# A change to a kernel

A Trainium2 kernel in raw Bass. Each change is traced through the code before it is run; then its result is given, and at the end why.

## The inputs

From the reference program:

~~~python
kernel_name = 'mk_flamingo_gated_d1_seqx_r2_96e7a1'
_drawn_inputs = setup_inputs
def setup_inputs(seed: int=0):
    np.random.seed(seed)
    _w = jnp.asarray
    def _rec_inputs():
        import jax
        import jax.numpy as jnp
        _rk = jax.random.key(seed)
        x = -7.109e-05 + 0.9999 * jax.random.normal(jax.random.fold_in(_rk, 1), (4, 1024, 2048), jnp.float32)
        _lenS = 1024 - jax.random.randint(jax.random.fold_in(_rk, 7), (4,), 0, max(1, 1024 // 4) + 1, jnp.int32)
        _lenS2 = 64 - jax.random.randint(jax.random.fold_in(_rk, 8), (4,), 0, max(1, 64 // 4) + 1, jnp.int32)
        _ctx_4096P = jax.random.normal(jax.random.fold_in(_rk, 11), (4, 16, 2048), jnp.float32)
        _ctx_4096c = jax.random.dirichlet(jax.random.fold_in(_rk, 511), 0.3 * jnp.ones((16,), jnp.float32), (4, 64))
        _ctx_4096t = jnp.einsum('bsk,bkd->bsd', _ctx_4096c, _ctx_4096P)
        _ctx_4096t = _ctx_4096t * jax.lax.rsqrt(jnp.mean(jnp.square(_ctx_4096t)) + 1e-12) * 0.953939
        ctx_4096 = -0.00010331 + 0.999899 * (_ctx_4096t + 0.3 * jax.random.normal(jax.random.fold_in(_rk, 611), (4, 64, 2048), jnp.float32))
        _g = jax.random.normal(jax.random.fold_in(_rk, 9001), (2, 1), jnp.float32)
        _g = jnp.sign(_g) * jnp.maximum(jnp.abs(_g), 1.0) + (_g == 0) * 1.0
        g_xattn = _g[0]
        g_ffn = _g[1]
        return (x, ctx_4096, g_xattn, g_ffn)
    x, ctx_4096, g_xattn, g_ffn = _rec_inputs()
    def _L0_xattn_setup():
        import jax, jax.numpy as jnp
        import numpy as np
        key = jax.random.key(seed)
        k1, k2 = jax.random.split(key)
        B, Lq, Lk, D = (16, 512, 1024, 2048)
        query = jax.random.normal(k1, (B, Lq, D), dtype=jnp.float32)
        key_t = jax.random.normal(k2, (B, Lk, D), dtype=jnp.float32)
        return {'query': query, 'key': key_t}
    _L0_xattn_all = _L0_xattn_setup()
    _L0_xattn_in = {k: v for k, v in _L0_xattn_all.items() if k in ()}
    del _L0_xattn_all
    def _L0_ffn_setup():
        import jax, jax.numpy as jnp
        import numpy as np
        def binarize_weight(W):
            alpha = jnp.mean(jnp.abs(W), axis=tuple(range(1, W.ndim)), keepdims=True)
            return alpha * jnp.sign(W)
        key = jax.random.key(seed)
        k1, k2, k3 = jax.random.split(key, 3)
        B, S, D_IN, D_OUT = (4, 1024, 2048, 2048)
        x = jax.random.normal(k1, (B, S, D_IN), dtype=jnp.float32)
        weight_real = jax.random.normal(k2, (D_OUT, D_IN), dtype=jnp.float32)
        bias = jax.random.normal(k3, (D_OUT,), dtype=jnp.float32)
        return {'x': x, 'weight_real': weight_real, 'bias': bias}
    _L0_ffn_all = _L0_ffn_setup()
    _L0_ffn_in = {k: v for k, v in _L0_ffn_all.items() if k in ('weight_real', 'bias')}
    del _L0_ffn_all
    return {'x': x, 'ctx_4096': ctx_4096, 'g_xattn': g_xattn, 'g_ffn': g_ffn, 'L0_ffn_weight_real': _L0_ffn_in['weight_real'], 'L0_ffn_bias': _L0_ffn_in['bias']}
def setup_inputs(seed=0):
    import zlib
    import numpy as np
    out = dict(_drawn_inputs(seed))
    spreads = {}
    factors = {}
    for name, (base, spread) in spreads.items():
        noise = np.random.default_rng([zlib.crc32(name.encode()), seed]).standard_normal(out[name].shape)
        drawn = base * np.exp(spread * noise) if base else spread * noise
        out[name] = jnp.asarray(drawn.astype(out[name].dtype))
    for name, factor in factors.items():
        out[name] = (out[name] * factor).astype(out[name].dtype)
    return out
~~~

## The kernel

This version passes the check below. Parts that the changes do not touch are left out, as marked.

~~~python
import concourse.bass as bass
from concourse import mybir
from contextlib import ExitStack
P = 128
BANK = 512
GROUP = BANK // P
LN_SCALE = 2.0 ** 10
PROB_SCALE = 2.0 ** 14
KEY_TOP = 2.0 ** 14
EPS = 1e-5
def flamingo_gated_kernel(
    nc: bass.Bass,
    x: bass.AP,
    ctx_keys: bass.AP,
    g_xattn: bass.AP,
    g_ffn: bass.AP,
    weight: bass.AP,
    bias: bass.AP,
    out: bass.AP,
):
    F32, F16, I32 = mybir.dt.float32, mybir.dt.float16, mybir.dt.int32
    ALU = mybir.AluOpType
    ACT = mybir.ActivationFunctionType
    X = mybir.AxisListType.X
    NB, S, D = x.shape
    NKEY = ctx_keys.shape[1]
    DO = weight.shape[0]
    NT = NB * S // P
    ND = D // P
    NC = D // BANK
    NG = ND // GROUP
    Q = P // 4
    NW = DO // P
    TILES_PER_BATCH = S // P
    RX, RW, RB = 4, 4, 3
    STEPS = 4
    FIRST = 3
    LOOPS = (NT - 5 - FIRST) // STEPS
    BLOCKS = 16
    assert NKEY * 2 == P and D == DO and NC == 4 and NG == 4 and NB == 4
    assert TILES_PER_BATCH == 2 * STEPS and NT == FIRST + STEPS * LOOPS + 5
    x_t = x.rearrange("b (t p) d -> (b t) p d", p=P)
    x_q = x.rearrange("b (t i c) (a n) -> (b t) a i c n", c=4, i=Q, a=4)
    out_t = out.rearrange("b (t p) d -> (b t) p d", p=P)
    ctx_t = ctx_keys.rearrange("(i b) k (a h n) -> i h (b k) a n", b=2, a=4, h=2)
    w_t = weight.rearrange("(t p) (a h n) -> t h p a n", p=P, a=4, h=2)
    SCORES_AT, PT_AT, C_AT, SPREAD_AT = 2, 4, {6: 0, 7: 1, 8: 2, 9: 3}, 8
    LATE_SCORES_AT, LATE_PT_AT, LATE_C_AT, LATE_SPREAD_AT = 9, 11, {12: 0, 13: 1, 14: 2, 15: 3}, 14
    LATE_FIRST_SPREAD_AT = 5
    PAIR_BLOCKS = 32
    PAIR_ORDER = [(0, 0), (0, 1), (1, 0), (1, 1), (0, 2), (1, 2), (0, 3), (1, 3)]
    PAIR_STATS = {9: 2, 15: 3}
    PAIR_PLACE = {10: 2, 16: 3}
    PAIR_SPREAD = {11: 2, 20: 3}
    PAIR_TURN = {13: 2, 22: 3}
    PAIR_SPLIT = {14: 2, 23: 3}
    PAIR_SCORES = {16: 2, 25: 3}
    PAIR_PT = {18: 2, 27: 3}
    PAIR_C = {19: (2, 0), 20: (2, 1), 21: (2, 2), 22: (2, 3), 28: (3, 0), 29: (3, 1), 30: (3, 2), 31: (3, 3)}
    PAIR_ALPHA = {1: 0, 5: 1, 17: 2, 25: 3}
    BEFORE_W = 20
    PAIR_W_COUNT = [3] * 4 + [1] * 4 + [2, 1] * 4 + [2] * 8 + [0] * 8
    PAIR_KEYS = {4: (0,), 5: (1,), 6: (2,), 7: (3,)}
    CHUNK_GROUPS = NG * GROUP
    setup_order = [("keys", n) for n in range(NG)] + [("w", m) for m in range(BEFORE_W)]
    pair_w = [range(BEFORE_W + sum(PAIR_W_COUNT[:k]), BEFORE_W + sum(PAIR_W_COUNT[:k + 1])) for k in range(PAIR_BLOCKS)]
    for k in range(PAIR_BLOCKS):
        setup_order += [("w", m) for m in pair_w[k]] + [("keys", NG + g) for g in PAIR_KEYS.get(k, ())]
        if k in PAIR_ALPHA:
            setup_order += [("alpha", PAIR_ALPHA[k])]
    def seq_y(t, n):
        return PAIR_ORDER.index((t, n)) if isinstance(t, int) and t < 2 else t * 4 + n
    with ExitStack() as ctx:
        def sb(name, shape, dt=F32):
            return ctx.enter_context(nc.sbuf_tensor(name, shape, dt))
        def psum(name, shape):
            return ctx.enter_context(nc.psum_tensor(name, shape, F32))
        def sem(name):
            return ctx.enter_context(nc.semaphore(name))
        kt_dram = nc.dram_tensor("kt_dram", [NB - 1, P, ND * P], F16, kind="Internal").ap()
        kd_dram = nc.dram_tensor("kd_dram", [NB - 1, NKEY, 2 * D], F16, kind="Internal").ap()
        wsign = sb("wsign", [P, ND, DO], F16)
        alpha_b = sb("alpha_b", [P, DO])
        bias_b = sb("bias_b", [P, DO])
        kt_cur = sb("kt_cur", [P, ND, P], F16)
        kd_cur = sb("kd_cur", [P, 2, D], F16)
        xr = sb("xr", [P, RX, D])
        x1t = sb("x1t", [P, 2, 2, D], F16)
        qt = sb("qt", [P, 2, D], F16)
        xs1 = sb("xs1", [P, D])
        xn1 = sb("xn1", [P, D])
        xn2 = sb("xn2", [P, D])
        xs2 = sb("xs2", [P, D])
        factors = sb("factors", [P, 2, 4])
        spread = sb("spread", [P, 2, 4])
        same_i = sb("same_i", [P, P])
        own_c = sb("own_c", [P, 4])
        ytmp = sb("ytmp", [P, 2, BANK])
        wstage = sb("wstage", [P, RW, D // 2])
        kts = [b.bitcast(F16).rearrange("p (b a k) -> p b a k", b=2, a=ND) for b in (xn2[:, :], xr[:, 2, :])]
        khl = [x1t[:, 0], xn1[:, :].bitcast(F16).rearrange("p (a n) -> p a n", a=2)]
        ident = sb("ident", [P, P])
        ident16 = sb("ident16", [P, P], F16)
        ones = sb("ones", [P, P])
        alpha_in = sb("alpha_in", [P, GROUP, P])
        abs_sum = sb("abs_sum", [P, 2 * NW])
        logits = sb("logits", [P, NKEY])
        ex = sb("ex", [P, NKEY])
        prob = sb("prob", [P, 2, NKEY], F16)
        pt = sb("pt", [P, P], F16)
        st1 = sb("st1", [P, NC, 6])
        st2 = sb("st2", [P, NC, 6])
        mv1 = sb("mv1", [P, 2])
        mv2 = sb("mv2", [P, 2])
        ve1 = sb("ve1", [P, 1])
        ve2 = sb("ve2", [P, 1])
        r1 = sb("r1", [P, 1])
        r2 = sb("r2", [P, 1])
        mr1 = sb("mr1", [P, 1])
        mr2 = sb("mr2", [P, 1])
        nm1 = sb("nm1", [P, 1])
        nm2 = sb("nm2", [P, 1])
        neg_half = sb("neg_half", [P, 1])
        eps = sb("eps", [P, 1])
        zero = sb("zero", [P, 1])
        row_max = sb("row_max", [P, 1])
        neg_max = sb("neg_max", [P, 1])
        sum_ex = sb("sum_ex", [P, 1])
        rec_ex = sb("rec_ex", [P, 1])
        coef = sb("coef", [P, 1])
        kmax2 = sb("kmax2", [P, 2])
        kmax = sb("kmax", [P, 1])
        kmax_all = sb("kmax_all", [P, 1])
        kpow = sb("kpow", [P, 1])
        kinv = sb("kinv", [P, 1])
        kscale = sb("kscale", [P, 1])
        lscale = sb("lscale", [P, 1])
        neg_lscale = sb("neg_lscale", [P, 1])
        gates = sb("gates", [P, 2])
        tanh_g = sb("tanh_g", [P, 2])
        gx = sb("gx", [P, 1])
        gy = sb("gy", [P, 1])
        y_ps = psum("y_ps", [P, 2, BANK])
        c_ps = psum("c_ps", [P, 2, BANK])
        s_ps = psum("s_ps", [P, BANK])
        setup_ps = psum("setup_ps", [P, RB, BANK])
        pt_ps = s_ps[:, 2 * P:2 * P + P // 2].bitcast(F16)
        consts_in = sem("consts_in")
# ... lines 149 to 201 left out
        rec_set = sem("rec_set")
        coef_set = sem("coef_set")
        prob_high = sem("prob_high")
        prob_set = sem("prob_set")
        pt_full = sem("pt_full")
        pt_set = sem("pt_set")
        c_ready = sem("c_ready")
        x1_set = sem("x1_set")
        stats2 = sem("stats2")
        mv2_set = sem("mv2_set")
        ve2_set = sem("ve2_set")
        r2_set = sem("r2_set")
        mr2_set = sem("mr2_set")
        nm2_set = sem("nm2_set")
        xn2_set = sem("xn2_set")
        turned2 = sem("turned2")
        x1b_set = sem("x1b_set")
        x1_high = sem("x1_high")
        x1t_set = sem("x1t_set")
        y_ready = sem("y_ready")
        y_scaled = sem("y_scaled")
        y_added = sem("y_added")
        def chunk(n):
            return slice(n * BANK, (n + 1) * BANK)
        def columns(row, h):
            return row.rearrange("p (a h n) -> p h a n", a=4, h=2)[:, h]
        def laid_out(slot, h):
            return xr[:, slot, D // 2 * h:D // 2 * (h + 1)].rearrange("p (a n) -> p a n", a=4)
        def move_to_quadrants(queue, dst, src, moved):
            for a in range(4):
                queue.dma_start(dst[Q * a:Q * (a + 1), :], src[:, chunk(a)]).then_inc(moved, 16)
        def move_x1(queue, u):
            queue.wait_ge(xn2_set, u + 1)
            move_to_quadrants(queue, xs2, xn2, moved2)
        block = ctx.enter_context(nc.Block())
        @block.sync
        def _(sp):
            def load_quadrants(u):
                if not (isinstance(u, int) and u == 0):
                    sp.wait_ge(turned1, u)
                for a in range(4):
                    sp.dma_start(xs1[Q * a:Q * (a + 1), :].rearrange("p (c n) -> p c n", c=4),
                                 x_q[u, a]).then_inc(xs1_in, 16)
            sp.dma_start(gates[:, 0:1], g_xattn.partition_broadcast(P)).then_inc(consts_in, 16)
            sp.dma_start(gates[:, 1:2], g_ffn.partition_broadcast(P)).then_inc(consts_in, 16)
            for i in range(2):
                for h in range(2):
                    sp.dma_start(xr[:, 2 + i, D // 2 * h:D // 2 * (h + 1)].rearrange("p (a n) -> p a n", a=4),
                                 ctx_t[i, h]).then_inc(ctx_in[i], 16)
            sp.dma_start(xr[:, 0, :], x_t[0]).then_inc(x_in[0], 16)
            load_quadrants(0)
            def load_w(h):
                if h >= RW:
                    before = h - RW
                    sp.wait_ge(w_tr, 2 * before + 2)
                    if before % 2 == 0:
                        sp.wait_ge(abs_dve, before // 2 + 1)
                    else:
                        sp.wait_ge(abs_act, before // 2 + 1)
                sp.dma_start(wstage[:, h % RW, :].rearrange("p (a n) -> p a n", a=4),
                             w_t[h // 2, h % 2]).then_inc(w_in[h % RW], 16)
            def load_kt(batch):
                sp.dma_start(kt_cur[:, :, :].rearrange("p a b -> p (a b)"), kt_dram[batch - 1]).then_inc(kt_in, 16)
            def load_kd(batch):
                for c in range(2):
                    sp.dma_start(kd_cur[NKEY * c:NKEY * (c + 1), :, :].rearrange("p a b -> p (a b)"),
                                 kd_dram[batch - 1]).then_inc(kd_in, 16)
            for h in range(RW):
                load_w(h)
                if h == 1:
                    sp.dma_start(xr[:, 1, :], x_t[1]).then_inc(x_in[1], 16)
            sp.wait_ge(k_low, NG)
            sp.dma_start(kt_cur[:, :, :], kts[0][:, 0]).then_inc(kt_in, 16)
            sp.wait_ge(khl_low, 1)
            for c in range(2):
                sp.dma_start(kd_cur[NKEY * c:NKEY * (c + 1), :, :], khl[0][0:NKEY]).then_inc(kd_in, 16)
            load_quadrants(1)
            for h in range(RW, 2 * NW):
                load_w(h)
                if h == 7:
                    sp.dma_start(bias_b[:, :], bias.partition_broadcast(P)).then_inc(bias_in, 16)
                if h == 9:
                    move_x1(sp, 0)
                if h == 11:
                    load_quadrants(2)
                if h == 16:
                    move_x1(sp, 1)
                if h == 18:
                    sp.wait_ge(kts_stored[1], 32)
                    sp.dma_start(xr[:, 2, :], x_t[2]).then_inc(x_in[2], 16)
                if h == 20:
                    sp.wait_ge(k_tr, 2 * NG)
                    sp.wait_ge(khl_low, 2)
                    sp.dma_start(xr[:, 3, :], x_t[3]).then_inc(x_in[3], 16)
                if h == 25:
                    load_quadrants(3)
            load_quadrants(4)
            move_x1(sp, 2)
            def store(u, r):
                sp.wait_ge(y_added, 7 if isinstance(u, int) and u == 0 else u * NC + NC)
                sp.dma_start(out_t[u], xr[:, r, :]).then_inc(out_done[r], 16)
            def reload(u, r, times):
                sp.wait_ge(out_done[r], times * 16)
                sp.dma_start(xr[:, r, :], x_t[u + RX]).then_inc(x_in[r], 16)
            store(0, 0)
            reload(0, 0, 1)
            move_x1(sp, 3)
            store(1, 1)
            reload(1, 1, 1)
            load_quadrants(5)
            move_x1(sp, 4)
            sp.wait_ge(kts_stored[0], 16)
            sp.wait_ge(kts_stored[1], 32)
            sp.wait_ge(khl_stored[0], 16)
            sp.wait_ge(khl_stored[1], 16 * 2)
            with sp.Fori(0, LOOPS) as i:
                for j in range(STEPS):
                    t, r = i * STEPS + (FIRST + j), (FIRST + j) % RX
                    store(t - 1, (r - 1) % RX)
                    reload(t - 1, (r - 1) % RX, i + (FIRST + j - 1) // RX + 1)
                    load_quadrants(t + 3)
                    if j == 2:
                        batch = (i + 2) // 2
                        sp.wait_ge(scores_ready, i * STEPS + 2 * STEPS)
                        load_kt(batch)
                        sp.wait_ge(c_ready, i * STEPS * NC + 2 * STEPS * NC)
                        load_kd(batch)
                    move_x1(sp, t + 2)
            for t in range(FIRST + STEPS * LOOPS, NT):
                store(t - 1, (t - 1) % RX)
                if t + 3 < NT:
                    reload(t - 1, (t - 1) % RX, (t - 1) // RX + 1)
                    load_quadrants(t + 3)
                if t + 2 < NT:
                    move_x1(sp, t + 2)
            store(NT - 1, (NT - 1) % RX)
            for r in range(RX):
                sp.wait_ge(out_done[r], 16 * (NT // RX))
        @block.gpsimd
        def _(pool):
            nc.gpsimd.memset(ident[:, :], 0.0).then_inc(ident_zero, 1)
            pool.wait_ge(ident_zero, 1)
            nc.gpsimd.affine_select(out=ident[:, :], in_=ident[:, :], compare_op=ALU.not_equal, fill=1.0, base=0,
                                    pattern=[[-1, P]], channel_multiplier=1).then_inc(ident_set, 1)
            nc.gpsimd.memset(neg_half[:, :], -0.5).then_inc(small_set, 1)
            nc.gpsimd.memset(eps[:, :], EPS).then_inc(small_set, 1)
            nc.gpsimd.memset(zero[:, :], 0.0).then_inc(small_set, 1)
            pool.wait_ge(small_set, 3)
            def rstd(u, mv, ve, r, mr, nm, mv_set, ve_set, r_set, mr_set, nm_set):
                pool.wait_ge(mv_set, u + 1)
                nc.gpsimd.tensor_tensor(ve[:, :], mv[:, 1:2], eps[:, :], ALU.add).then_inc(ve_set, 1)
                pool.wait_ge(ve_set, u + 1)
                nc.gpsimd.tensor_tensor(r[:, :], ve[:, :], neg_half[:, :], ALU.pow).then_inc(r_set, 1)
                pool.wait_ge(r_set, u + 1)
                nc.gpsimd.tensor_tensor(mr[:, :], mv[:, 0:1], r[:, :], ALU.mult).then_inc(mr_set, 1)
                pool.wait_ge(mr_set, u + 1)
                nc.gpsimd.tensor_tensor(nm[:, :], zero[:, :], mr[:, :], ALU.subtract).then_inc(nm_set, 1)
            def rstd1(u):
                rstd(u, mv1, ve1, r1, mr1, nm1, mv1_set, ve1_set, r1_set, mr1_set, nm1_set)
            def rstd2(u):
                rstd(u, mv2, ve2, r2, mr2, nm2, mv2_set, ve2_set, r2_set, mr2_set, nm2_set)
            def add_bias(u, r):
                pool.wait_ge(xn2_set, u + 1)
                nc.gpsimd.tensor_tensor(xr[:, r, :], xr[:, r, :], bias_b[:, :], ALU.add).then_inc(x1b_set, 1)
            pool.wait_ge(kmax_set, 1)
            nc.gpsimd.partition_all_reduce(kmax_all[:, :], kmax[:, :], P, bass.bass_isa.ReduceOp.max).then_inc(kmax_all_set, 1)
            rstd1(0)
            def store_kt(i):
                pool.wait_ge(k_low, NG * (i + 1))
                for b in range(2):
                    if 2 * i + b > 0:
                        pool.dma_start(kt_dram[2 * i + b - 1].rearrange("p (a k) -> p a k", a=ND),
                                       kts[i][:, b]).then_inc(kts_stored[i], 16)
            def store_kd(i):
                pool.wait_ge(khl_low, i + 1)
                for b in range(2):
                    if 2 * i + b > 0:
                        pool.dma_start(kd_dram[2 * i + b - 1],
                                       khl[i][NKEY * b:NKEY * (b + 1)].rearrange("p a b -> p (a b)")).then_inc(khl_stored[i], 16)
# ... lines 381 to 400 left out
            def step(t, r, attention=True, ln1=True):
                if ln1:
                    rstd1(t + 3)
                if attention:
                    rstd2(t + 2)
                    add_bias(t + 2, (r + 2) % RX)
# ... lines 407 to 412 left out
        def _(act):
            def normalise1(u):
                act.wait_ge(spread_full, u + 1)
                nc.scalar.copy(spread[:, :, :].rearrange("p a b -> p (a b)"), s_ps[:, 0:8]).then_inc(spread_set, 1)
                act.wait_ge(spread_set, u + 1)
                act.wait_ge(xs1_in, u * 64 + 64)
                for c in range(4):
                    last = nc.scalar.activation(xs1[:, chunk(c)], xs1[:, chunk(c)], ACT.Identity,
                                                bias=spread[:, 1, c:c + 1], scale=spread[:, 0, c:c + 1])
                last.then_inc(xs1_set, 1)
            def normalise2(u, r):
                act.wait_ge(nm2_set, u + 1)
                if not (isinstance(u, int) and u == 0):
                    act.wait_ge(x1t_set, u)
                nc.scalar.activation(xn2[:, :], xr[:, r, :], ACT.Identity, bias=nm2[:, :],
                                     scale=r2[:, :]).then_inc(xn2_set, 1)
            def high_q(u):
                act.wait_ge(turned1, u + 1)
                if not (isinstance(u, int) and u == 0):
                    act.wait_ge(scores_ready, u)
                nc.scalar.activation(qt[:, 0, :], xn1[:, :], ACT.Copy, scale=LN_SCALE).then_inc(q_high, 1)
            def high_x1(u, slot):
                act.wait_ge(turned2, u + 1)
                if not isinstance(u, int) or u >= 3:
                    act.wait_ge(y_ready, u * NC - NC)
                elif u == 2:
                    act.wait_ge(y_ready, 7)
                nc.scalar.activation(x1t[:, slot, 0, :], xn2[:, :], ACT.Copy, scale=LN_SCALE).then_inc(x1_high, 1)
            def exp(u):
                act.wait_ge(neg_max_set, u + 1)
                nc.scalar.activation(ex[:, :], logits[:, :], ACT.Exp, bias=neg_max[:, :], scale=lscale[:, :],
                                     accum_out=sum_ex[:, :]).then_inc(ex_set, 1)
            def copy_pt(u):
                if not (isinstance(u, int) and u == 0):
                    act.wait_ge(c_ready, u * NC)
                act.wait_ge(pt_full, u + 1)
                nc.scalar.copy(pt[:, :], pt_ps).then_inc(pt_set, 1)
            def sign_group(m):
                w, g = m // NG, m % NG
                act.wait_ge(w_tr, m + 1)
                nc.scalar.activation(wsign[:, GROUP * g:GROUP * (g + 1), P * w:P * (w + 1)],
                                     setup_ps[:, setup_order.index(("w", m)) % RB, :].rearrange("p (a b) -> p a b", a=GROUP),
                                     ACT.Sign).then_inc(w_signed, 1)
            def abs_half(h):
                act.wait_ge(w_in[h % RW], 16 * (h // RW + 1))
                act.wait_ge(w_tr, 2 * h + 2)
                nc.scalar.activation(wstage[:, h % RW, :], wstage[:, h % RW, :], ACT.Abs,
                                     accum_out=abs_sum[:, h:h + 1]).then_inc(abs_act, 1)
            def sign_groups(groups):
                for m in groups:
                    sign_group(m)
                    if m % NG == NG - 1:
                        abs_half(2 * (m // NG) + 1)
            def key_high(i, g):
                act.wait_ge(k_tr, NG * i + g + 1)
                src = setup_ps[:, setup_order.index(("keys", NG * i + g)) % RB, :].rearrange(
                    "p (a b k) -> p b a k", a=GROUP, b=2)
                for b in range(2):
                    last = nc.scalar.activation(kts[i][:, b, GROUP * g:GROUP * (g + 1), 0:NKEY], src[:, b], ACT.Copy,
                                                scale=kscale[:, :])
                last.then_inc(k_high, 1)
            def khl_high_part(i):
                act.wait_ge(ctx_in[i], 32)
                for h in range(2):
                    last = nc.scalar.activation(columns(khl[i][:, 0, :], h), laid_out(2 + i, h), ACT.Copy,
                                                scale=kscale[:, :])
                last.then_inc(khl_high, 1)
            act.wait_ge(consts_in, 32)
            nc.scalar.activation(tanh_g[:, :], gates[:, :], ACT.Tanh).then_inc(tanh_set, 1)
            act.wait_ge(kchain, 4)
            for g in range(NG):
                key_high(0, g)
            normalise1(0)
            khl_high_part(0)
            high_q(0)
            sign_groups(range(8))
            exp(0)
            copy_pt(0)
            normalise1(1)
            sign_groups(range(8, 12))
            act.wait_ge(kts_stored[0], 16)
            act.wait_ge(kt_in, 16)
            normalise2(0, 0)
            high_q(1)
            sign_groups(range(12, 16))
            act.wait_ge(khl_stored[0], 16)
            act.wait_ge(kd_in, 32)
            high_x1(0, 0)
            exp(1)
            sign_groups(range(16, 18))
            copy_pt(1)
            sign_groups(range(18, BEFORE_W))
            for k in range(PAIR_BLOCKS):
                if k == 1:
                    normalise2(1, 1)
                sign_groups(pair_w[k])
                if k == 4:
                    high_x1(1, 1)
                for g in PAIR_KEYS.get(k, ()):
                    key_high(1, g)
                if k == 8:
                    act.wait_ge(q_set, 2)
                    khl_high_part(1)
                if k in PAIR_SPREAD:
                    normalise1(PAIR_SPREAD[k])
                if k in PAIR_SPLIT:
                    high_q(PAIR_SPLIT[k])
                if k in PAIR_SCORES:
                    exp(PAIR_SCORES[k])
                if k in PAIR_PT:
                    copy_pt(PAIR_PT[k])
                if k == 23:
                    normalise2(2, 2)
                if k == 28:
                    high_x1(2, 0)
            normalise2(3, 3)
            normalise1(4)
            high_q(4)
            high_x1(3, 1)
            exp(4)
            copy_pt(4)
            normalise1(5)
            normalise2(4, 0)
            high_q(5)
            def step(t, r, x1=True, attention=True, ln1=True):
                if x1:
                    high_x1(t + 1, (r + 1) % 2)
                if attention:
                    exp(t + 2)
                    copy_pt(t + 2)
                if ln1:
                    normalise1(t + 3)
                if attention:
                    normalise2(t + 2, (r + 2) % RX)
                if ln1:
                    high_q(t + 3)
            with act.Fori(0, LOOPS) as i:
                for j in range(STEPS):
                    step(i * STEPS + (FIRST + j), (FIRST + j) % RX)
            for t in range(FIRST + STEPS * LOOPS, NT):
                step(t, t % RX, x1=t + 1 < NT, attention=t + 2 < NT, ln1=t + 3 < NT)
        @block.vector
        def _(dve):
            def norm_stats1(u, r, n):
                if n == 0:
                    dve.wait_ge(x_in[r], (u - r) * (16 // RX) + 16)
                nc.vector.bn_stats(st1[:, n, :], xr[:, r, chunk(n)]).then_inc(stats1, 1)
            def stats1_done(u):
                dve.wait_ge(stats1, u * NC + NC)
            def norm_mean1(u):
                nc.vector.bn_aggr(mv1[:, :], st1[:, :, :].rearrange("p a b -> p (a b)")).then_inc(mv1_set, 1)
            def stats2_done(u):
                dve.wait_ge(stats2, u * NC + NC)
            def norm_mean2(u):
                nc.vector.bn_aggr(mv2[:, :], st2[:, :, :].rearrange("p a b -> p (a b)")).then_inc(mv2_set, 1)
            def ln1_mean(u, r):
                for n in range(NC):
                    norm_stats1(u, r, n)
                stats1_done(u)
                norm_mean1(u)
            def turn(dst, src):
                for h in range(2):
                    last = nc.vector.transpose(
                        dst[:, D // 2 * h:D // 2 * (h + 1)].rearrange("p (k i c) -> p k c i", k=8, c=4),
                        src[:, :].rearrange("p (c h j k) -> p h k c j", c=4, h=2, j=Q)[:, h])
                return last
            def place_factors(u):
                dve.wait_ge(nm1_set, u + 1)
                nc.vector.tensor_scalar(factors[:, 0, :], own_c[:, :], r1[:, 0:1], None, ALU.mult)
                nc.vector.tensor_scalar(factors[:, 1, :], own_c[:, :], nm1[:, 0:1], None, ALU.mult).then_inc(factors_set, 1)
            def turn_q(u):
                dve.wait_ge(xs1_set, u + 1)
                turn(xn1, xs1).then_inc(turned1, 1)
            def turn_x1(u):
                dve.wait_ge(moved2, u * 64 + 64)
                turn(xn2, xs2).then_inc(turned2, 1)
            def low_q(u):
                dve.wait_ge(q_high, u + 1)
                nc.vector.scalar_tensor_tensor(out=qt[:, 1, :], in0=xn1[:, :], scalar=LN_SCALE, in1=qt[:, 0, :],
                                               op0=ALU.mult, op1=ALU.subtract).then_inc(q_set, 1)
            def low_x1(u, slot):
                dve.wait_ge(x1_high, u + 1)
                nc.vector.scalar_tensor_tensor(out=x1t[:, slot, 1, :], in0=xn2[:, :], scalar=LN_SCALE,
                                               in1=x1t[:, slot, 0, :], op0=ALU.mult, op1=ALU.subtract).then_inc(x1t_set, 1)
            def max_logits(u):
                dve.wait_ge(scores_ready, u + 1)
                nc.vector.tensor_reduce(logits[:, :], s_ps[:, 0:P].rearrange("p (h k) -> p k h", h=2), X,
                                        ALU.add).then_inc(logits_set, 1)
                dve.wait_ge(logits_set, u + 1)
                nc.vector.tensor_reduce(row_max[:, :], logits[:, :], X, ALU.max).then_inc(max_set, 1)
                dve.wait_ge(max_set, u + 1)
                nc.vector.tensor_scalar(neg_max[:, :], row_max[:, :], neg_lscale[:, 0:1], None,
                                        ALU.mult).then_inc(neg_max_set, 1)
            def split_probs(u):
                dve.wait_ge(ex_set, u + 1)
                nc.vector.tensor_scalar(prob[:, 0, :], ex[:, :], PROB_SCALE, None, ALU.mult).then_inc(prob_high, 1)
                nc.vector.reciprocal(rec_ex[:, :], sum_ex[:, :]).then_inc(rec_set, 1)
                dve.wait_ge(prob_high, u + 1)
                nc.vector.scalar_tensor_tensor(out=prob[:, 1, :], in0=ex[:, :], scalar=PROB_SCALE, in1=prob[:, 0, :],
                                               op0=ALU.mult, op1=ALU.subtract).then_inc(prob_set, 1)
                dve.wait_ge(rec_set, u + 1)
                nc.vector.tensor_scalar(coef[:, :], rec_ex[:, :], gx[:, 0:1], None, ALU.mult).then_inc(coef_set, 1)
            def add_attention(u, r, n):
                dve.wait_ge(c_ready, u * NC + (n + 1))
                if n == 0:
                    dve.wait_ge(coef_set, u + 1)
                nc.vector.scalar_tensor_tensor(out=xr[:, r, chunk(n)], in0=c_ps[:, n % 2, :], scalar=coef[:, 0:1],
                                               in1=xr[:, r, chunk(n)], op0=ALU.mult, op1=ALU.add).then_inc(x1_set, 1)
            def norm_stats2(u, r, n):
                dve.wait_ge(x1_set, u * NC + (n + 1))
                nc.vector.bn_stats(st2[:, n, :], xr[:, r, chunk(n)]).then_inc(stats2, 1)
            def scale_y(t, n, r):
                k = seq_y(t, n)
                bank = (k if isinstance(k, int) else n) % 2
                dve.wait_ge(y_ready, k + 1)
                nc.vector.tensor_tensor(ytmp[:, bank, :], y_ps[:, bank, :], alpha_b[:, chunk(n)],
                                        ALU.mult).then_inc(y_scaled, 1)
            def add_y(t, n, r):
                k = seq_y(t, n)
                bank = (k if isinstance(k, int) else n) % 2
                dve.wait_ge(y_scaled, k + 1)
                dve.wait_ge(x1b_set, t + 1)
                nc.vector.tensor_tensor(xr[:, r, chunk(n)], ytmp[:, bank, :], xr[:, r, chunk(n)],
                                        ALU.add).then_inc(y_added, 1)
            def finish_y(t, n, r):
                scale_y(t, n, r)
                add_y(t, n, r)
            def sum_abs(w):
                h = 2 * w
                dve.wait_ge(w_in[h % RW], 16 * (h // RW + 1))
                nc.vector.tensor_reduce(abs_sum[:, h:h + 1], wstage[:, h % RW, :], X, ALU.add,
                                        apply_absolute_value=True).then_inc(abs_dve, 1)
            def spread_alpha(w):
                dve.wait_ge(abs_dve, w + 1)
                dve.wait_ge(abs_act, w + 1)
                if w >= GROUP:
                    dve.wait_ge(alpha_tr, w // GROUP)
                nc.vector.tensor_scalar(alpha_in[:, w % GROUP, :], ones[:, :], abs_sum[:, 2 * w:2 * w + 1],
                                        abs_sum[:, 2 * w + 1:2 * w + 2], ALU.mult, ALU.add).then_inc(alpha_in_set, 1)
            def take_alpha(n):
                dve.wait_ge(alpha_tr, n + 1)
                nc.vector.tensor_scalar(alpha_b[:, chunk(n)], setup_ps[:, setup_order.index(("alpha", n)) % RB, :],
                                        gy[:, 0:1], None, ALU.mult).then_inc(alpha_set, 1)
            def key_low(i, g):
                dve.wait_ge(k_high, NG * i + g + 1)
                src = setup_ps[:, setup_order.index(("keys", NG * i + g)) % RB, :].rearrange(
                    "p (a b k) -> p b a k", a=GROUP, b=2)
                for b in range(2):
                    dst = kts[i][:, b, GROUP * g:GROUP * (g + 1), :]
                    last = nc.vector.scalar_tensor_tensor(out=dst[:, :, NKEY:], in0=src[:, b], scalar=kscale[:, 0:1],
                                                          in1=dst[:, :, 0:NKEY], op0=ALU.mult, op1=ALU.subtract)
                last.then_inc(k_low, 1)
            def khl_low_part(i):
                dve.wait_ge(khl_high, i + 1)
                for h in range(2):
                    last = nc.vector.scalar_tensor_tensor(
                        out=columns(khl[i][:, 1, :], h), in0=laid_out(2 + i, h), scalar=kscale[:, 0:1],
                        in1=columns(khl[i][:, 0, :], h), op0=ALU.mult, op1=ALU.subtract)
                last.then_inc(khl_low, 1)
            nc.vector.memset(ones[:, :], 1.0).then_inc(ones_set, 1)
            dve.wait_ge(ident_set, 1)
            nc.vector.tensor_reduce(own_c[:, :], ident[:, :].rearrange("p (i c) -> p c i", c=4), X,
                                    ALU.add).then_inc(spreader_set, 1)
            for a in range(4):
                nc.vector.tensor_reduce(same_i[:, Q * a:Q * (a + 1)], ident[:, :].rearrange("p (i c) -> p i c", c=4), X,
                                        ALU.add).then_inc(spreader_set, 1)
            nc.vector.tensor_copy(ident16[:, :], ident[:, :]).then_inc(ident16_set, 1)
            dve.wait_ge(spreader_set, 5)
            for i in range(2):
                dve.wait_ge(ctx_in[i], 32)
                nc.vector.tensor_reduce(kmax2[:, i:i + 1], xr[:, 2 + i, :], X, ALU.max,
                                        apply_absolute_value=True).then_inc(kmax2_set, 1)
            dve.wait_ge(kmax2_set, 2)
            nc.vector.tensor_reduce(kmax[:, :], kmax2[:, :], X, ALU.max).then_inc(kmax_set, 1)
            dve.wait_ge(kmax_all_set, 1)
            nc.vector.tensor_scalar(kpow[:, :].bitcast(I32), kmax_all[:, :].bitcast(I32), 0x7F800000, None,
                                    ALU.bitwise_and).then_inc(kchain, 1)
            dve.wait_ge(kchain, 1)
            nc.vector.tensor_scalar(kinv[:, :], kpow[:, :], 2.0 ** -90, 1.0 / KEY_TOP, ALU.max, ALU.mult).then_inc(kchain, 1)
            dve.wait_ge(kchain, 2)
            nc.vector.reciprocal(kscale[:, :], kinv[:, :]).then_inc(kchain, 1)
            dve.wait_ge(kchain, 3)
            nc.vector.tensor_scalar(lscale[:, :], kinv[:, :], 1.0 / LN_SCALE, None, ALU.mult).then_inc(kchain, 1)
            nc.vector.tensor_scalar(neg_lscale[:, :], kinv[:, :], -1.0 / LN_SCALE, None, ALU.mult).then_inc(kchain, 1)
            dve.wait_ge(tanh_set, 1)
            nc.vector.tensor_scalar(gx[:, :], tanh_g[:, 0:1], kinv[:, 0:1], 1.0 / PROB_SCALE, ALU.mult,
                                    ALU.mult).then_inc(gchain, 1)
            nc.vector.tensor_scalar(gy[:, :], tanh_g[:, 1:2], 1.0 / (D * LN_SCALE), None, ALU.mult).then_inc(gchain, 1)
            dve.wait_ge(kchain, 5)
            dve.wait_ge(gchain, 2)
            ln1_mean(0, 0)
            key_low(0, 0)
            place_factors(0)
            for g in range(1, NG):
                key_low(0, g)
            turn_q(0)
            khl_low_part(0)
            low_q(0)
            ln1_mean(1, 1)
            sum_abs(0)
            place_factors(1)
            sum_abs(1)
            max_logits(0)
            split_probs(0)
            for n in range(NC):
                add_attention(0, 0, n)
                norm_stats2(0, 0, n)
            stats2_done(0)
            norm_mean2(0)
            sum_abs(2)
            turn_q(1)
            dve.wait_ge(bias_in, 16)
            nc.vector.tensor_scalar(bias_b[:, :], bias_b[:, :], tanh_g[:, 1:2], None, ALU.mult).then_inc(gchain, 1)
            low_q(1)
            sum_abs(3)
            turn_x1(0)
            max_logits(1)
            split_probs(1)
            low_x1(0, 0)
            add_attention(1, 1, 0)
            norm_stats2(1, 1, 0)
            add_attention(1, 1, 1)
            norm_stats2(1, 1, 1)
            sum_abs(4)
            for n in range(2, NC):
                add_attention(1, 1, n)
                norm_stats2(1, 1, n)
            stats2_done(1)
            norm_mean2(1)
            dve.wait_ge(ones_set, 1)
            for w in range(GROUP):
                spread_alpha(w)
            for k in range(PAIR_BLOCKS):
                if k - 1 in PAIR_ALPHA:
                    take_alpha(PAIR_ALPHA[k - 1])
                for m in pair_w[k]:
                    if m % NG == 0 and m > BEFORE_W:
                        sum_abs(m // NG)
                if k == 0:
                    sum_abs(BEFORE_W // NG)
                if k == 1:
                    spread_alpha(BEFORE_W // NG - 1)
                for g in PAIR_KEYS.get(k, ()):
                    key_low(1, g)
                if k == 8:
                    khl_low_part(1)
                for m in pair_w[k]:
                    if m % NG == NG - 1:
                        spread_alpha(m // NG)
                if k in PAIR_STATS:
                    ln1_mean(PAIR_STATS[k], PAIR_STATS[k])
                if k in PAIR_PLACE:
                    place_factors(PAIR_PLACE[k])
                if k in PAIR_TURN:
                    if PAIR_TURN[k] == 2:
                        dve.wait_ge(khl_stored[1], 16 * 2)
                    turn_q(PAIR_TURN[k])
                if k in PAIR_SPLIT:
                    low_q(PAIR_SPLIT[k])
                if k in PAIR_SCORES:
                    max_logits(PAIR_SCORES[k])
                    split_probs(PAIR_SCORES[k])
                if k in PAIR_C:
                    u, n = PAIR_C[k]
                    add_attention(u, u, n)
                    norm_stats2(u, u, n)
                    if n == NC - 1:
                        stats2_done(u)
                        norm_mean2(u)
                if k % 4 == 3 and k < 31:
                    t, n = PAIR_ORDER[k // 4]
                    if t == 0:
                        dve.wait_ge(alpha_set, n + 1)
                    finish_y(t, n, t)
                if k == 3:
                    turn_x1(1)
                if k == 4:
                    low_x1(1, 1)
                if k == 27:
                    turn_x1(2)
                if k == 28:
                    low_x1(2, 0)
            finish_y(*PAIR_ORDER[7], 1)
            ln1_mean(4, 0)
            finish_y(2, 0, 2)
            place_factors(4)
            turn_q(4)
            turn_x1(3)
            low_q(4)
            finish_y(2, 1, 2)
            low_x1(3, 1)
            max_logits(4)
            split_probs(4)
            ln1_mean(5, 1)
            place_factors(5)
            finish_y(2, 2, 2)
            for n in range(NC):
                add_attention(4, 0, n)
                norm_stats2(4, 0, n)
            stats2_done(4)
            norm_mean2(4)
            turn_q(5)
            low_q(5)
            def step(t, r, x1=True, attention=True, ln1=True):
                a, ra = t + 2, (r + 2) % RX
                a1, ra1 = t + 3, (r + 3) % RX
                finish_y(t - 1, 3, (r - 1) % RX)
                if x1:
                    turn_x1(t + 1)
                if attention:
                    max_logits(a)
                    split_probs(a)
                if x1:
                    low_x1(t + 1, (r + 1) % 2)
                if ln1:
                    for n in range(NC):
                        norm_stats1(a1, ra1, n)
                    stats1_done(a1)
                scale_y(t, 0, r)
                if ln1:
                    norm_mean1(a1)
                add_y(t, 0, r)
                for n in range(NC):
                    if attention:
                        add_attention(a, ra, n)
                        norm_stats2(a, ra, n)
                    if ln1 and n == 0:
                        place_factors(a1)
                if attention:
                    stats2_done(a)
# ... lines 843 to 858 left out
        def _(pe):
            def through_bank(kind, src, done):
                n = setup_order.index(kind)
                if n >= RB:
                    what, m = setup_order[n - RB]
                    pe.wait_ge({"keys": k_low, "w": w_signed, "alpha": alpha_set}[what], m + 1)
                for b in range(GROUP):
                    last = nc.tensor.transpose(setup_ps[:, n % RB, P * b:P * (b + 1)], src(b), ident[:, :])
                last.then_inc(done, 1)
            def transpose_keys(i, g):
                if g == 0:
                    pe.wait_ge(ctx_in[i], 32)
                rows = xr[:, 2 + i, D // 2 * (g // 2):D // 2 * (g // 2 + 1)].rearrange("p (m k) -> p k m", k=8)
                through_bank(("keys", NG * i + g), lambda b: rows[:, GROUP * (g % 2) + b], k_tr)
            def transpose_w(m):
                h = m // 2
                if m % 2 == 0:
                    pe.wait_ge(w_in[h % RW], 16 * (h // RW + 1))
                rows = wstage[:, h % RW, :].rearrange("p (m k) -> p k m", k=8)
                through_bank(("w", m), lambda b: rows[:, GROUP * (m % 2) + b], w_tr)
            def transpose_alpha(n):
                pe.wait_ge(alpha_in_set, GROUP * (n + 1))
                through_bank(("alpha", n), lambda b: alpha_in[:, b, :], alpha_tr)
            def spread_factors(u):
                if isinstance(u, int) and u == 0:
                    pe.wait_ge(spreader_set, 5)
                pe.wait_ge(factors_set, u + 1)
                nc.tensor.matmul(s_ps[:, 0:8], same_i[:, :], factors[:, :, :].rearrange("p a b -> p (a b)"), start=True,
                                 stop=True).then_inc(spread_full, 1)
            def scores(u):
                pe.wait_ge(q_set, u + 1)
                for k in range(ND):
                    for part in range(2):
                        last = nc.tensor.matmul(s_ps[:, 0:P], qt[:, part, P * k:P * (k + 1)], kt_cur[:, k, :],
                                                start=(k == 0 and part == 0), stop=(k == ND - 1 and part == 1))
                last.then_inc(scores_ready, 1)
            def transpose_probs(u):
                pe.wait_ge(prob_set, u + 1)
                nc.tensor.transpose(pt_ps, prob[:, :, :].rearrange("p a b -> p (a b)"), ident16[:, :]).then_inc(pt_full, 1)
            def attend(u, n):
                if n == 0:
                    pe.wait_ge(pt_set, u + 1)
                if not (isinstance(u, int) and u == 0 and n < 2):
                    pe.wait_ge(x1_set, u * NC + (n - 1))
                for part in range(2):
                    last = nc.tensor.matmul(c_ps[:, n % 2, :], pt[:, :], kd_cur[:, part, chunk(n)],
                                            start=(part == 0), stop=(part == 1))
                last.then_inc(c_ready, 1)
            def ffn_block(bank, slot, n, q):
                for k in range(4 * q, 4 * q + 4):
                    for part in range(2):
                        last = nc.tensor.matmul(y_ps[:, bank, :], x1t[:, slot, part, P * k:P * (k + 1)],
                                                wsign[:, k, chunk(n)], start=(k == 0 and part == 0),
                                                stop=(k == ND - 1 and part == 1))
                if q == 3:
                    last.then_inc(y_ready, 1)
            pe.wait_ge(ident_set, 1)
            for g in range(NG):
                transpose_keys(0, g)
            spread_factors(0)
# ... lines 919 to 942 left out
            for k in range(PAIR_BLOCKS):
# ... lines 944 to 955 left out
                for m in pair_w[k]:
                    transpose_w(m)
                for g in PAIR_KEYS.get(k, ()):
                    transpose_keys(1, g)
                if k in PAIR_ALPHA:
# ... lines 961 to 999 left out
_INS = ['x', 'ctx_4096', 'g_xattn', 'g_ffn', 'L0_ffn_weight_real', 'L0_ffn_bias']
_OUTS = [((4, 1024, 2048), 'float32')]
def kernel(**inputs):
# ... lines 1003 to 1008 left out
    for name in _INS:
        a = _np.ascontiguousarray(inputs[name])
        arrays[f"in_{name}_dram"] = a
        args.append(nc.dram_tensor(f"in_{name}_dram", a.shape, _mybir.dt.from_np(a.dtype), kind="ExternalInput").ap())
    for i, (shape, dtype) in enumerate(_OUTS):
        dt = _mybir.dt.from_np(_np.dtype(dtype))
        args.append(nc.dram_tensor(f"out_{i}_dram", shape, dt, kind="ExternalOutput").ap())
# ... lines 1016 to 1020 left out
~~~

## The check

Each version is built for the chip and then run in the instruction-level simulator with its race detector on. The run must end, and the outputs must be finite and agree with the reference within bounds. A version can fail by a data race, a semaphore race, a deadlock, NaN or inf, wrong values, a read of memory that it has not written, or a refusal by the build. The simulator fills memory that was never written with NaN and refuses most reads of bytes that still belong to an earlier tile.

## Change 1, to the kernel above

~~~diff
--- before.py
+++ after.py
@@ -60,7 +60,7 @@
     PAIR_ALPHA = {1: 0, 5: 1, 17: 2, 25: 3}
     BEFORE_W = 20
     PAIR_W_COUNT = [3] * 4 + [1] * 4 + [2, 1] * 4 + [2] * 8 + [0] * 8
-    PAIR_KEYS = {4: (0,), 5: (1,), 6: (2,), 7: (3,)}
+    PAIR_KEYS = {1: (0,), 2: (1,), 3: (2,), 4: (3,)}
     CHUNK_GROUPS = NG * GROUP
     setup_order = [("keys", n) for n in range(NG)] + [("w", m) for m in range(BEFORE_W)]
     pair_w = [range(BEFORE_W + sum(PAIR_W_COUNT[:k]), BEFORE_W + sum(PAIR_W_COUNT[:k + 1])) for k in range(PAIR_BLOCKS)]
@@ -284,12 +284,12 @@
                     move_x1(sp, 0)
                 if h == 11:
                     load_quadrants(2)
-                if h == 16:
+                if h == 13:
                     move_x1(sp, 1)
-                if h == 18:
+                if h == 20:
                     sp.wait_ge(kts_stored[1], 32)
                     sp.dma_start(xr[:, 2, :], x_t[2]).then_inc(x_in[2], 16)
-                if h == 20:
+                if h == 21:
                     sp.wait_ge(k_tr, 2 * NG)
                     sp.wait_ge(khl_low, 2)
                     sp.dma_start(xr[:, 3, :], x_t[3]).then_inc(x_in[3], 16)
@@ -506,11 +506,11 @@
                 if k == 1:
                     normalise2(1, 1)
                 sign_groups(pair_w[k])
-                if k == 4:
-                    high_x1(1, 1)
                 for g in PAIR_KEYS.get(k, ()):
                     key_high(1, g)
-                if k == 8:
+                if k == 3:
+                    high_x1(1, 1)
+                if k == 6:
                     act.wait_ge(q_set, 2)
                     khl_high_part(1)
                 if k in PAIR_SPREAD:
@@ -727,18 +727,19 @@
             sum_abs(3)
             turn_x1(0)
             max_logits(1)
+            sum_abs(4)
             split_probs(1)
             low_x1(0, 0)
             add_attention(1, 1, 0)
             norm_stats2(1, 1, 0)
             add_attention(1, 1, 1)
             norm_stats2(1, 1, 1)
-            sum_abs(4)
             for n in range(2, NC):
                 add_attention(1, 1, n)
                 norm_stats2(1, 1, n)
             stats2_done(1)
             norm_mean2(1)
+            sum_abs(5)
             dve.wait_ge(ones_set, 1)
             for w in range(GROUP):
                 spread_alpha(w)
@@ -748,13 +749,11 @@
                 for m in pair_w[k]:
                     if m % NG == 0 and m > BEFORE_W:
                         sum_abs(m // NG)
-                if k == 0:
-                    sum_abs(BEFORE_W // NG)
                 if k == 1:
                     spread_alpha(BEFORE_W // NG - 1)
                 for g in PAIR_KEYS.get(k, ()):
                     key_low(1, g)
-                if k == 8:
+                if k == 6:
                     khl_low_part(1)
                 for m in pair_w[k]:
                     if m % NG == NG - 1:
~~~

### Trace

1. The hunks, in order.
 - `PAIR_KEYS` moves from blocks 4..7 to 1..4. It feeds `setup_order`, so it alters the three `setup_ps` banks and the `k_low`, `w_signed` and `alpha_set` waits in `through_bank`.
 - SP: `move_x1(sp, 1)` moves from h 16 to 13 (`xs2`, `moved2`). The `x_t[2]` load moves from 18 to 20 and the `x_t[3]` load from 20 to 21 (`xr` slots 2 and 3).
 - ACT: `high_x1(1, 1)` moves from block 4 to 3, and after `key_high`. `khl_high_part(1)` moves from 8 to 6 (`khl[1]`, which is `xn1`).
 - DVE: `sum_abs(4)` moves before `split_probs(1)`, `sum_abs(5)` moves before the first `spread_alpha`, and `khl_low_part(1)` moves from 8 to 6.

2. The ring by hand. `PAIR_W_COUNT` gives block 0: w20-22; 1: w23-25; 2: w26-28; 3: w29-31; 4: w32; 5: w33; 6: w34; 7: w35; 8: w36, w37. The new order is w23, w24, w25, key4, alpha0 | w26, w27, w28, key5 | w29, w30, w31, key6 | w32, key7 | w33, alpha1 | w34 | w35 | w36. PE issues w, then keys, then alpha, which agrees. Parts of the PE loop are left out; their lines do not change.

3. Does any bank wait point at a later consumer? With RB = 3:
 - key4 waits for w23 signed and alpha0 for w24.
 - w26 waits for w25, w27 for key4 (`k_low` 5), w28 for alpha0 (`alpha_set` 1), key5 for w26.
 - w29 waits for w27, w30 for w28, w31 for key5 (`k_low` 6), key6 for w29.
 - w32 waits for w30, key7 for w31, w33 for key6 (`k_low` 7), alpha1 for w32, w34 for key7 (`k_low` 8), w36 for alpha1 (`alpha_set` 2).
 
 `k_low` 5 comes in DVE block 1, `alpha_set` 1 from `take_alpha(0)` at the head of DVE block 2, `k_low` 6 in block 2, 7 in block 3, 8 in block 4, and `alpha_set` 2 at block 6. Each precedes its need.

4. DVE block 1: can it stall PE? `spread_alpha(4)` waits `alpha_tr` 1, ahead of `key_low(1, 0)`. PE reaches alpha0 with only w24 signed, and key4's transposes need no `k_low` from this block. `key_low(1, 0)` then waits `k_high` 5, which ACT gives after signing w23-25. `abs_half(11)` at m = 23 needs half 11, already loaded. `spread_alpha(5)` needs `abs_act` 6, which is that `abs_half(11)`. No cycle.

5. Do ACT and PE collide in a bank? The skill page on PSUM says two engines in one bank and quadrant raise a collision, so each hand-over must be ordered. `key_high` waits `k_tr`; `key_low` waits `k_high`; the next writer waits `k_low`, `w_signed` or `alpha_set` by the table in step 3. The index expressions of readers use the same `setup_order.index(...) % RB`, so the bank follows the change on all engines.

6. `sum_abs(4)` before `split_probs(1)`. It waits `w_in[0]` at 48, that is, half 8. `load_w(8)` waits `w_tr` 10 and `abs_dve` 3. `sum_abs(2)` is already earlier on DVE. ACT must have signed 12..15 before `exp(1)`, so PE's first ten groups do not depend on `split_probs(1)`. On SP, `load_w(7)` needs `abs_act` 2, from `sign_groups(range(8))`. The wait is met.

7. `sum_abs(5)` reads half 10; `load_w(10)` waits `w_tr` 14 and `abs_dve` 4. SP passes `move_x1(sp, 0)` on the way, needing `xn2_set` 1, which ACT gives before `exp(1)`. The removed `k == 0` call is the same call, and `m > BEFORE_W` keeps m = 20 from repeating it; the order 0,1,...,5,6 of `abs_dve` holds.

8. Does `move_x1(sp, 1)` at h 13 starve the weights? It waits `xn2_set` 2, from `normalise2(1, 1)` at the head of ACT block 1. Before that ACT needs w22, half 11. DVE's `norm_mean2(1)` needs half 8; `x1t_set` 1 needs `low_x1(0, 0)`. `load_w(13)` itself waits `w_tr` 20 and `abs_act` 5 (`abs_half(9)`, m = 19, before block 0). Halves 0 to 13 are issued before the move, so nothing upstream needs half 14. Its first user is m = 28 in block 2.

9. Could the earlier move overwrite `xs2` while `turn_x1(0)` reads it? `xn2_set` 2 follows `x1t_set` 1, from `low_x1(0, 0)`, which waits `x1_high` 1, which waits `turned2` 1. That is the completion of `turn_x1(0)`. The `moved2` value 64 has likewise been consumed by then.

10. ACT block 3: `high_x1(1, 1)` waits `turned2` 2, from DVE block 3 after `key_low(1, 2)`, `spread_alpha(7)` and `finish_y(0, 0, 0)`. `key_low(1, 2)` needs `k_high` 7, and `key_high(1, 2)` now stands before `high_x1` in ACT. `spread_alpha(7)` needs `abs_half(15)`, also before it, and `abs_dve` 8, given by `sum_abs(7)` in block 2. `finish_y` needs `y_ready` 1 from PE's first four blocks and `alpha_set` 1 from block 2. None needs ACT work after `high_x1`. `key_high(1, 3)` comes in block 4, and DVE waits for it only there. No cycle here.

11. `low_x1(1, 1)` at the end of DVE block 4 finds `x1_high` 2. `xn2` is written by `turn_x1(1)` only after `moved2` 128, so the copy-out has read it; `normalise2(2, 2)` waits `x1t_set` 2.

12. `key_high(1, g)` writes `kts[1]`, which lies over `xr` slot 2, earlier than before. Are the first context rows still being read? PE read them for `k_tr` 4, which ACT awaited. ACT's own `khl_high_part(0)` and DVE's `khl_low_part(0)` are both covered by `act.wait_ge(khl_stored[0], 16)`: `store_kd(0)` waits `khl_low` 1, and `khl_low_part(0)` waits `khl_high` 1. Closed.

13. `khl_high_part(1)` at block 6 writes `xn1`. `act.wait_ge(q_set, 2)` orders the end of `low_q(1)`; `high_q(1)` is on ACT itself and `q_set` 2 follows `q_high` 2. `turn_q(2)` at block 13 still waits `khl_stored[1]` at 32. Slot 3 is read by both halves and freed by `khl_low` 2.

14. SP at h 20: `load_w(20)` waits `w_tr` 34 and `abs_dve` 9 (`sum_abs(8)` in block 4). Then `kts_stored[1]` 32 needs `k_low` 8, of block 4. Halves up to 20 carry weights through m = 41, so blocks 4 to 8 do not need half 21. `load_w(21)` waits `w_tr` 36 and `abs_act` 9, both of block 7. At h 21 the waits are `k_tr` 8 and `khl_low` 2, of block 6. `ln1_mean(2, 2)` at block 9 and `ln1_mean(3, 3)` at block 15 find their `x_in`. The Pool order around `store_kt(1)` is left out; its inputs only come earlier.

15. Weighing: no fault was met. The riskiest new access is `key_high(1, 0)` writing `xr` slot 2 in block 1, closed by `act.wait_ge(khl_stored[0], 16)`. The riskiest new wait is `high_x1(1, 1)` in block 3, closed by its new place after `key_high`. The forecast is a pass, with the unprinted PE and Pool lines as the remaining doubt.

Verdict before the run: it passes the check (chance of passing: 87 in 100).

### Result

The version passed the check.

## Why change 1 passed

A near version deadlocked:

~~~text
DeadlockException: Deadlock detected!
simulate(): machine quiescent with 23 timeline(s) still parked — deadlock:
  core 0 I-143: parked on SemWait { wait: SyncWait { sync_type: semaphore, id: 141, ant_name: Some("w_tr"), wait_mode: sem_ge_imm, wait_value: Some(34), wait_reg: None }, receive_overhead_ns: 0 }
  core 0 I-1460: parked on SemWait { wait: SyncWait { sync_type: semaphore, id: 139, ant_name: Some("k_high"), wait_mode: sem_ge_imm, wait_value: Some(7), wait_reg: None }, receive_overhead_ns: 7 }
[cut]
~~~

From that version to this one:

~~~diff
--- before.py
+++ after.py
@@ -507,8 +507,8 @@
                     normalise2(1, 1)
                 sign_groups(pair_w[k])
+                for g in PAIR_KEYS.get(k, ()):
+                    key_high(1, g)
                 if k == 3:
                     high_x1(1, 1)
-                for g in PAIR_KEYS.get(k, ()):
-                    key_high(1, g)
                 if k == 6:
                     act.wait_ge(q_set, 2)
~~~

The order most easily broken is in ACT's block 3. `high_x1(1, 1)` waits `turned2` 2, given by `turn_x1(1)` at the end of DVE block 3. That block first runs `key_low(1, 2)`, which waits `k_high` 4·1 + 2 + 1 = 7, given only by ACT's `key_high(1, 2)`. This version issues `key_high(1, g)` ahead of `if k == 3: high_x1(1, 1)`, so the count arrives first.

The near version has `high_x1` first: ACT waits for DVE and DVE for ACT. Its message shows `k_high` parked at 7; the only printed wait on `k_high` is in `key_low`, so this is `key_low(1, 2)`. The `w_tr` 34 wait is likely SP's `load_w(20)` (2·16 + 2). It follows from the cycle: w33, the 34th weight group, needs `k_low` 7, which that same `key_low` would give. ACT's own parked wait lies in the cut part.

The original order `high_x1` then `key_high` was safe because the keys began with group 0 in block 4. DVE's `turn_x1(1)` in block 3 came before any `key_low(1, g)`.

The deciding rule comes from the code: each engine's waits stand in its program order. The Trainium skill agrees that ScalarE and VectorE queues are strict FIFO.

On a chip. No chip run of this version is shown, and a pass in the simulator leaves that open.

The trace in hindsight. Step 10 decided it: it names the `turned2` 2 wait, `key_low(1, 2)`'s need of `k_high` 7, and `key_high` now ahead of `high_x1`. The near run confirms that this order carries the result. The ring table of step 3, recounted with RB = 3, stands, including w33 on `k_low` 7. Steps 6, 10 and 14 rest partly on left-out lines: the PE lines before and inside the paired loop, and Pool's order around `store_kt(1)`. The pass settles those doubts for the simulator only.

To carry over. When work is moved to an earlier block of a loop shared by several engines, check inside each block whether an engine waits for another before issuing what that other engine needs first; here `key_high` had to precede `high_x1` once both fell in block 3.
